# A change to a kernel

A Trainium2 kernel in raw Bass. Each change is traced through the code before it is run; then its result is given, and at the end why.

## The inputs

From the reference program:

~~~python
kernel_name = 'mk_gnn_resnorm_d4_gnn_r64_650d6b'
~~~

The reference program's inputs, by name, type and shape:

~~~text
x: float32 [100000, 48]
src: int32 [25000]
dst: int32 [25000]
edge_attr_40: float32 [25000, 40]
edge_type_8: int32 [25000]
edge_weight: float32 [25000]
edge_weight1: float32 [25000, 1]
node_type_119: int32 [100000]
node_vec: float32 [100000]
L0_gnn_W1: float32 [48, 40]
L0_gnn_b1: float32 [48]
L0_gnn_W2: float32 [48, 48]
L0_gnn_b2: float32 [48]
L0_gnn_emb: float32 [119, 32]
L0_gnn_adaptW: float32 [32, 32]
L0_gnn_gamma: float32 [48]
L0_gnn_beta: float32 [48]
L1_gnn_lap_coefs: float32 [11]
L1_gnn_mf_weights: float32 [1, 11, 1]
L2_gnn_W: float32 [48, 48]
L2_gnn_b: float32 [48]
L3_gnn_weight1: float32 [8, 48, 48]
L3_gnn_weight2: float32 [8, 48, 48]
L3_gnn_bias1: float32 [48]
L3_gnn_bias2: float32 [48]
~~~

## The kernel

This version passes the check below. Parts that the changes do not touch are left out, as marked.

~~~python
from contextlib import ExitStack
import numpy as np
import concourse.bass as bass
from concourse import mybir
from concourse.alu_op_type import AluOpType as ALU
ACT = mybir.ActivationFunctionType
AX = mybir.AxisListType
F32 = mybir.dt.float32
I32 = mybir.dt.int32
I16 = mybir.dt.int16
BF16 = mybir.dt.bfloat16
RMAX = bass.bass_isa.ReduceOp.max
P = 128
N = 100000
E = 25000
D = 48
R = 40
# ... lines 18 to 27 left out
T = 8 * (-(-E // (8 * P)))
EP = T * P
TB = 4
# ... lines 31 to 41 left out
PI = float(np.pi)
# ... lines 43 to 64 left out
def program(nc, a, out):
    with ExitStack() as ctx:
# ... lines 67 to 91 left out
        sink = sb("sink", [P, TB])
# ... lines 93 to 140 left out
        with ExitStack() as ph, nc.Block() as block:
            def tmp(name, shape, dt=F32):
                return ph.enter_context(nc.sbuf_tensor(name, shape, dt))
# ... lines 144 to 194 left out
            def _(pool):
# ... lines 196 to 198 left out
                pool.iota(sink[:, :], pattern=[[0, TB // 2], [P, 2]], base=SINK, channel_multiplier=1,
# ... lines 200 to 217 left out
            def _(dve):
# ... lines 219 to 249 left out
                link(dve.tensor_scalar(cutw[:, :], cutw[:, :], 1.0, 0.5, ALU.add, ALU.mult))
                link(dve.tensor_scalar(dist[:, :], dist[:, :], CUTOFF, None, ALU.is_lt))
                link(dve.tensor_tensor(cutw[:, :], cutw[:, :], dist[:, :], ALU.mult))
# ... lines 253 to 258 left out
                for i in range(1, K):
                    link(dve.tensor_tensor(coef[:, 3, i:i + 1], coef[:, 3, i - 1:i], coef[:, 2, i:i + 1],
                                           ALU.mult))
                link(dve.tensor_copy(coef[:, 4, 0:1], coef[:, 1, 0:1]))
                link(dve.tensor_tensor(coef[:, 4, 1:K + 1], coef[:, 1, 1:K + 1], coef[:, 3, 0:K], ALU.mult))
                jv = jac[:, :].rearrange("p (k i) -> p k i", i=K + 1)
                link(dve.tensor_tensor(jv, jv, coef[:, 4:5, :].to_broadcast([P, K + 1, K + 1]), ALU.mult))
                link(dve.tensor_reduce(qk[:, 0:K + 1], jv, AX.X, ALU.add))
                link(dve.tensor_scalar(qk[:, K + 1:K + 2], qk[:, 0:1], 1.0, None, ALU.add))
# ... lines 268 to 330 left out
        def edge_dmas(pool, xt, aggt, xg, gidx, rows, sidx, s_gi, s_gx, s_rows, s_si, s_add, lead=2):
            def gather(s, u):
                pool.indirect_dma_start(
                    out=xg[:, s, u, :], out_offset=None, in_=xt,
                    in_offset=bass.IndirectOffsetOnAxis(ap=gidx[:, s, u:u + 1], axis=0)).then_inc(s_gx[s], 16)
            def add(s, u):
                pool.indirect_dma_start(
                    out=aggt, out_offset=bass.IndirectOffsetOnAxis(ap=sidx[:, s, u:u + 1], axis=0),
                    in_=rows[:, s, u, :], in_offset=None, compute_op=ALU.add).then_inc(s_add[s], 16)
            def step(q, s):
# ... lines 341 to 346 left out
                for g in range(2):
# ... lines 348 to 350 left out
                    add(s, 2 * g)
                    add(s, 2 * g + 1)
                    if exists(i + lead):
                        if g == 0:
                            pool.wait_ge(s_gi, i + (lead + 1))
# ... lines 356 to 358 left out
            for j in range(lead):
                pool.wait_ge(s_gi, j + 1)
# ... lines 361 to 378 left out
        with ExitStack() as ph, nc.Block() as block:
            def tmp(name, shape, dt=F32):
                return ph.enter_context(nc.sbuf_tensor(name, shape, dt))
# ... lines 382 to 409 left out
            s_gx = [sem(f"l0_target_rows_got{s}") for s in range(2)]
            s_gi = sem("l0_gather_index")
# ... lines 412 to 444 left out
            def _(pool):
# ... lines 446 to 448 left out
                edge_dmas(pool, xz_t.bitcast(F32), agg0_t, xg, gidx, rows, sidx, s_gi, s_gx, s_rows, s_si, s_add)
            @block.scalar
            def _(act):
# ... lines 452 to 460 left out
                def step(q, s):
# ... lines 462 to 464 left out
                    if exists(i + 2):
                        act.wait_ge(s_gx[s], q * 64 + 64)
                        act.nop(nofuse=True)
                        act.copy(gidx[:, s, :], dst_i[:, bass.ds((i + 2) * TB, TB)]).then_inc(s_gi, 1)
# ... lines 469 to 473 left out
                for s in range(2):
                    act.copy(gidx[:, s, :], dst_i[:, s * TB:(s + 1) * TB]).then_inc(s_gi, 1)
# ... lines 476 to 530 left out
            def _(dve):
                STEPS = 5
                n = [0, 0]
                def chain(ins):
                    n[0] += 1
                    ins.then_inc(s_v, 1)
                    dve.wait_ge(s_v, n[1] + n[0])
# ... lines 538 to 544 left out
                def matrices(qj, s):
# ... lines 546 to 552 left out
                    for u in range(TB):
                        ins = dve.scalar_tensor_tensor(out=junk[:, u, :], in0=keys[:, s, u // 2, :],
                                                       scalar=src_f[:, bass.ds(j * TB + u, 1)],
                                                       in1=earlier[:, u % 2, :], op0=ALU.is_equal, op1=ALU.mult,
# ... lines 557 to 559 left out
                    chain(dve.scalar_tensor_tensor(out=rank[:, :], in0=rank[:, :], scalar=1.0, in1=sink[:, :],
                                                   op0=ALU.min, op1=ALU.mult))
# ... lines 562 to 565 left out
                def step(q, s):
# ... lines 567 to 569 left out
                    dve.wait_ge(s_gx[s], q * 64 + 64)
                    dve.wait_ge(s_sum, i + 1)
                    dve.tensor_tensor(wgt[:, :], cutw[:, bass.ds(i * TB, TB)], xg[:, s, :, D], ALU.mult)
# ... lines 573 to 575 left out
                    for u in range(TB):
                        ins = dve.scalar_tensor_tensor(out=junk2[:, u, :], in0=iota_f[:, :],
                                                       scalar=kind_d[:, u:u + 1], in1=logit_p[:, s, u, 0:NEL],
                                                       op0=ALU.is_equal, op1=ALU.mult,
# ... lines 580 to 582 left out
                    for u in range(TB):
                        ins = dve.scalar_tensor_tensor(out=gated[:, u, :], in0=gate_p[:, s, u, 0:D],
                                                       scalar=logit[:, u:u + 1], in1=xg[:, s, u, 0:D],
                                                       op0=ALU.add, op1=ALU.mult)
                    chain(ins)
                    for u in range(TB):
                        ins = dve.tensor_scalar(msg[:, u, 0:D], gated[:, u, :], wgt[:, u:u + 1], None, ALU.mult)
# ... lines 590 to 645 left out
        class Norm:
# ... lines 647 to 661 left out
            def centre(self, dve, c, s, did, need, k):
                need(did(dve.tensor_reduce(self.stat[:, s, 0, :], self.x[:, s, :, :], AX.X, ALU.add)))
                need(did(dve.tensor_scalar(self.stat[:, s, 0, :], self.stat[:, s, 0, :], -1.0 / D, None,
                                           ALU.mult)))
                dve.tensor_tensor(self.x[:, s, :, :], self.x[:, s, :, :],
                                  self.stat[:, s, 0, :].unsqueeze(2).to_broadcast([P, CH, D]),
                                  ALU.add).then_inc(self.s_cent, 1)
            def variance(self, dve, c, s, did, need, k):
                dve.wait_ge(self.s_sq, self.count(c, k))
                need(did(dve.tensor_reduce(self.stat[:, s, 1, :], self.sq[:, s, :, :], AX.X, ALU.add)))
                dve.tensor_scalar(self.stat[:, s, 1, :], self.stat[:, s, 1, :], 1.0 / D, EPS, ALU.mult,
                                  ALU.add).then_inc(self.s_var, 1)
            def scale(self, dve, c, s, did, need, k, out):
                dve.wait_ge(self.s_root, self.count(c, k))
                need(did(dve.reciprocal(self.stat[:, s, 2, :], self.stat[:, s, 2, :])))
                return dve.tensor_tensor(out[:, s, :, :], self.x[:, s, :, :],
                                         self.stat[:, s, 2, :].unsqueeze(2).to_broadcast([P, CH, D]), ALU.mult)
# ... lines 679 to 706 left out
        with ExitStack() as ph, nc.Block() as block:
            def tmp(name, shape, dt=F32):
                return ph.enter_context(nc.sbuf_tensor(name, shape, dt))
# ... lines 710 to 763 left out
                    pool.wait_ge(s_got[h], T // 2 * 16)
                    keep(h, slice((T - (2 - h) * SR) * 2, (T - (1 - h) * SR) * 2))
            @block.scalar
            def _(act):
                act.wait_ge(s_nr, 1)
                act.activation(cj_n[:, :], cj_n[:, :], ACT.Sqrt).then_inc(s_nr, 1)
                def step(q, s):
                    c = q * 2 + s
                    ln.square(act, c, s, 0)
                    if later(c):
                        ln.square(act, c - 1, 1 - s, 1)
                    ln.root(act, c, s, 0)
                    if later(c):
                        ln.root(act, c - 1, 1 - s, 1)
                    act.wait_ge(s_sc, c + 1)
                    for d in range(D):
                        ins = act.activation(x[:, s, :, d], x[:, s, :, d], ACT.Identity,
                                             bias=betab[:, d:d + 1], scale=gammab[:, d:d + 1])
                    ins.then_inc(s_aff, 1)
                chunks(act, step)
                ln.square(act, NC - 1, 1, 1)
                ln.root(act, NC - 1, 1, 1)
            @block.vector
            def _(dve):
                n = [0, 0, 2 * 13]
                did, need = chain_of(dve, s_v, n)
                def again(c, s):
                    dve.wait_ge(s_aff, c + 1)
                    need(did(dve.tensor_tensor(x[:, s, :, :], x[:, s, :, :], xin[:, s, :, 0:D], ALU.add)))
                    dve.sem_inc(s_used, 1)
                    ln.centre(dve, c, s, did, need, 1)
                def finish(c, s):
                    ln.scale(dve, c, s, did, need, 1, sq).then_inc(s_res, 1)
                def step(q, s):
                    c = q * 2 + s
                    if later(q):
                        dve.wait_ge(s_res, c - 1)
                    dve.wait_ge(s_ld[s], loaded(0, q))
                    need(did(dve.tensor_scalar(stat[:, s, 0, :], agg[:, s, :, D], 1e-8, None, ALU.max)))
                    need(did(dve.reciprocal(stat[:, s, 1, :], stat[:, s, 0, :])))
                    need(did(dve.tensor_tensor(x[:, s, :, :], agg[:, s, :, 0:D],
                                               stat[:, s, 1, :].unsqueeze(2).to_broadcast([P, CH, D]),
                                               ALU.mult)))
                    dve.sem_inc(s_aggu, 1)
                    need(did(dve.tensor_tensor(x[:, s, :, :], x[:, s, :, :], xin[:, s, :, 0:D], ALU.add)))
                    if later(q):
                        dve.wait_ge(s_st[s], q * 16)
                    ln.centre(dve, c, s, did, need, 0)
                    if later(c):
                        again(c - 1, 1 - s)
                    ln.variance(dve, c, s, did, need, 0)
                    if later(c):
                        ln.variance(dve, c - 1, 1 - s, did, need, 1)
                    ln.scale(dve, c, s, did, need, 0, x).then_inc(s_sc, 1)
                    if later(c):
                        finish(c - 1, 1 - s)
                dve.wait_ge(s_n, 16)
                need(did(dve.tensor_scalar(cj_n[:, :], indeg_n[:, :], 1.0, None, ALU.max)))
                dve.reciprocal(cj_n[:, :], cj_n[:, :]).then_inc(s_nr, 1)
                need(did(dve.tensor_scalar(indeg_n[:, :], indeg_n[:, :], 1.0, None, ALU.min)))
                need(did(dve.tensor_scalar(none_n[:, :], indeg_n[:, :], -1.0, 1.0, ALU.mult, ALU.add)))
                dve.wait_ge(s_nr, 2)
                need(did(dve.tensor_tensor(dinv_n[:, :], cj_n[:, :], indeg_n[:, :], ALU.mult)))
                chunks(dve, step, n)
                again(NC - 1, 1)
                ln.variance(dve, NC - 1, 1, did, need, 1)
                finish(NC - 1, 1)
                dve.wait_ge(s_kept, T // SR)
        with ExitStack() as ph, nc.Block() as block:
            def tmp(name, shape, dt=F32):
                return ph.enter_context(nc.sbuf_tensor(name, shape, dt))
            def ptmp(name, shape, dt=F32):
                return ph.enter_context(nc.psum_tensor(name, shape, dt))
            TL = T + TB
            TOP = 256
# ... lines 839 to 845 stand in the diff
            key = tmp("key", [P, T])
            ttop = tmp("ttop", [P, TL])
            best = tmp("best", [P, 8])
            order = tmp("order", [P, T + 8])
            live = tmp("live", [P, T + 8])
            eid_f = tmp("eid_f", [P, T + 8])
            eid = tmp("eid", [P, T + 8], I32)
            ebase = tmp("ebase", [P, 1])
            count = tmp("count", [P, 1])
            sizes_f = tmp("sizes_f", [1, 4])
            sizes = tmp("sizes", [1, 4], I32)
            gi = tmp("gi", [P, TL], I32)
            ri = tmp("ri", [P, TL], I32)
            ci = tmp("ci", [P, TL], I32)
            level = tmp("level", [P, 3 * K])
            off = tmp("off", [P, 2])
            qcur = tmp("qcur", [P, 1])
            gidx = tmp("p_gidx", [P, TB], I32)
            sidx_r = tmp("p_sidx_r", [P, TB], I32)
            sidx_y = tmp("p_sidx_y", [P, TB], I32)
            cidx = tmp("p_cidx", [P, TB], I32)
            lidx = tmp("p_lidx", [P, 2, 2], I32)
            lring = tmp("p_lring", [P, 2, 2, 4])
            fidx = tmp("p_fidx", [P, 2, 2], I32)
            fring = tmp("p_fring", [P, 2, 2, D])
            fjunk = tmp("p_fjunk", [P, 2, 2, D])
            fcount = tmp("p_fcount", [P, 2, 2])
            xg = tmp("p_xg", [P, TB, D])
            xc = tmp("p_xc", [P, TB, D])
            dkey = tmp("p_dkey", [P, TB])
            keys = tmp("p_keys", [P, TB, P])
            same = tmp("p_same", [P, TB, GE])
            junk = tmp("p_junk", [P, TB, GE])
            rank = tmp("p_rank", [P, TB])
            msg = tmp("p_msg", [P, TB, D])
            rows_r = tmp("p_rows_r", [P, TB, D])
            rows_y = tmp("p_rows_y", [P, TB, D])
            keys_p = ptmp("keys_p", [P, TB, P])
            sum_p = ptmp("psum_p", [P, TB, 128])
            cnt_p = ptmp("cnt_p", [P, 512])
            s_lv = sem("p_level_constants")
            s_edge = sem("p_edge_table")
            s_cnt = sem("p_count")
            s_cntt = sem("p_count_turned")
            s_nx = sem("p_list_sizes")
            s_ei = sem("p_edge_ids")
            s_li = sem("p_list_index")
            s_lg = [sem(f"p_list_rows{h}") for h in range(2)]
            s_lf = sem("p_list_ring_free")
            s_go = sem("p_level_ready")
            s_q = sem("p_coefficient")
            s_gi = sem("p_gather_index")
            s_gx = sem("p_rows_got")
            s_xc = sem("p_rows_copied")
            s_dk = sem("p_target_keys")
            s_kt = sem("p_keys_turned")
            s_kc = sem("p_keys_copied")
            s_sir = sem("p_power_index")
            s_siy = sem("p_filter_index")
            s_msg = sem("p_messages")
            s_sum = sem("p_sums")
            s_rr = sem("p_power_rows_ready")
            s_ry = sem("p_filter_rows_ready")
            s_addr = sem("p_added_powers")
            s_addy = sem("p_added_filter")
            s_ci = sem("p_clear_index")
            s_cl = sem("p_cleared")
            s_fi = sem("p_flag_index")
            s_fg = [sem(f"p_flag_rows{h}") for h in range(2)]
            s_ff = sem("p_flag_ring_free")
            s_v = sem("p_chain")
            s_root = sem("p_first_weights")
            H2 = 2
            class Levels:
# ... lines 920 to 947 left out
            def _(pool):
                pool.iota(ebase[:, :], pattern=[[0, 1]], base=TOP - EP, channel_multiplier=T,
# ... lines 950 to 963 left out
                def gather(u):
                    pool.indirect_dma_start(
                        out=xg[:, u, :], out_offset=None, in_=pow_t,
                        in_offset=bass.IndirectOffsetOnAxis(ap=gidx[:, u:u + 1], axis=0)).then_inc(s_gx, 16)
                def add(tbl, idx, rows, done, u):
                    pool.indirect_dma_start(
                        out=tbl, out_offset=bass.IndirectOffsetOnAxis(ap=idx[:, u:u + 1], axis=0),
                        in_=rows[:, u, :], in_offset=None, compute_op=ALU.add).then_inc(done, 16)
                lv = Levels(pool, "pool")
                pool.wait_ge(s_edge, 33)
                build(lv.first, 0)
                pool.wait_ge(s_pow, 48 * pieces(y_t, W1))
                pool.wait_ge(s_y, 16 * pieces(y_t, W1))
                def power(k, refine):
                    n, c, m, b = lv.here()
                    pool.wait_ge(s_gi, c + k + 1)
                    pool.nop(nofuse=True)
                    for u in range(TB):
                        gather(u)
                    pool.wait_ge(s_cl, b * 64)
                    pool.nop(nofuse=True)
                    with pool.Fori(0, n) as i:
                        pool.wait_ge(s_xc, c + i + 1)
                        pool.wait_ge(s_gi, c + k + i + 2)
                        pool.nop(nofuse=True)
                        gather(0)
                        gather(1)
                        for g in range(2):
                            if g == 1:
                                gather(2)
                                gather(3)
                            for tbl, idx, rows, done, ready, sent in (
                                    (pow_t, sidx_r, rows_r, s_addr, s_rr, s_sir),
                                    (y_t, sidx_y, rows_y, s_addy, s_ry, s_siy)):
                                if g == 0:
                                    pool.wait_ge(ready, c + i + 1)
                                    pool.wait_ge(sent, c + i + 1)
                                pool.wait_ge(done, (c + i) * 64 + 32 * g)
                                pool.nop(nofuse=True)
                                for u in (2 * g, 2 * g + 1):
                                    add(tbl, idx, rows, done, u)
                    pool.wait_ge(s_gx, (c + k + n + 1) * 64)
                    pool.nop(nofuse=True)
                    with pool.Fori(0, m) as i:
                        pool.wait_ge(s_ci, b + i + 1)
                        pool.nop(nofuse=True)
                        for u in range(TB):
                            if u == GE // P:
                                pool.wait_ge(s_cl, (b + i) * 64 + 32)
                                pool.nop(nofuse=True)
                            pool.indirect_dma_start(
                                out=pow_t, out_offset=bass.IndirectOffsetOnAxis(ap=cidx[:, u:u + 1], axis=0),
                                in_=zeros[:, 0:D], in_offset=None).then_inc(s_cl, 16)
                    lv.passed(n, c, m, b)
                    pool.wait_ge(s_addr, (c + n) * 64)
                    pool.nop(nofuse=True)
                    if refine:
                        with pool.Fori(0, n) as i:
                            for h in range(2):
                                pool.wait_ge(s_fi, (c + i) * 2 + (h + 1))
                                pool.wait_ge(s_ff, (c + i) * 2 + (h + 1))
                                pool.nop(nofuse=True)
                                for u in range(H2):
                                    pool.indirect_dma_start(
                                        out=fring[:, h, u, :], out_offset=None, in_=pow_t,
                                        in_offset=bass.IndirectOffsetOnAxis(ap=fidx[:, h, u:u + 1], axis=0),
                                    ).then_inc(s_fg[h], 16)
                        pool.wait_ge(s_nx, k + 2)
                        build(lv.sizes(), c + n)
                with pool.Fori(0, REFINED) as k:
                    power(k, True)
                with pool.Fori(REFINED, K) as k:
                    power(k, False)
            @block.scalar
            def _(act):
                def build(n, c):
                    with act.Fori(0, n) as i:
                        for h in range(2):
                            act.wait_ge(s_lg[h], (c + i) * (16 * H2))
                            act.nop(nofuse=True)
                            act.copy(lidx[:, h, :], eid[:, bass.ds(i * TB + h * H2, H2)]).then_inc(s_li, 1)
                lv = Levels(act, "act")
                act.wait_ge(s_ei, 1)
                build(lv.first, 0)
                act.wait_ge(s_root, 1)
# ... lines 1049 to 1055 stand in the diff
                    act.wait_ge(s_q, k + 1)
                    with act.Fori(0, n) as i:
                        act.wait_ge(s_kt, c + i + 1)
                        act.wait_ge(s_siy, c + i)
                        act.activation(keys[:, :, :], keys_p[:, :, :], ACT.Copy).then_inc(s_kc, 1)
                        act.wait_ge(s_gx, (c + k + i) * 64 + 64)
                        act.wait_ge(s_msg, c + i)
                        act.nop(nofuse=True)
                        act.copy(xc[:, :, :], xg[:, :, :]).then_inc(s_xc, 1)
                        act.copy(gidx[:, :], gi[:, bass.ds(i * TB + TB, TB)]).then_inc(s_gi, 1)
                        act.wait_ge(s_sum, c + i + 1)
                        act.wait_ge(s_addr, (c + i) * 64)
                        act.activation(rows_r[:, :, :], sum_p[:, :, 0:D], ACT.Copy).then_inc(s_rr, 1)
# ... lines 1069 to 1074 stand in the diff
                        act.copy(cidx[:, :], ci[:, bass.ds(i * TB, TB)]).then_inc(s_ci, 1)
                    lv.passed(n, c, m, b)
                    if refine:
                        with act.Fori(0, n) as i:
                            for h in range(2):
                                act.wait_ge(s_fg[h], (c + i) * (16 * H2))
                                act.nop(nofuse=True)
                                act.copy(fidx[:, h, :], ri[:, bass.ds(i * TB + h * H2, H2)]).then_inc(s_fi, 1)
                        act.wait_ge(s_nx, k + 2)
                        new = lv.sizes()
                        act.wait_ge(s_ei, k + 2)
                        build(new, c + n)
                with act.Fori(0, REFINED) as k:
                    power(k, True)
                with act.Fori(REFINED, K) as k:
                    power(k, False)
            @block.tensor
            def _(pe):
                pe.wait_ge(s_cnt, 1)
                pe.transpose(cnt_p[0:1, 0:P], count[:, 0:1], ident[:, :]).then_inc(s_cntt, 1)
                lv = Levels(pe, "pe")
                def power(k, refine):
                    n, c, m, b = lv.here()
                    with pe.Fori(0, n) as i:
                        pe.wait_ge(s_dk, c + i + 1)
                        pe.wait_ge(s_kc, c + i)
                        pe.nop(nofuse=True)
                        for u in range(TB):
                            ins = pe.transpose(keys_p[:, u, :], dkey[:, u:u + 1].to_broadcast([P, P]), ident[:, :])
                        ins.then_inc(s_kt, 1)
                        pe.wait_ge(s_msg, c + i + 1)
                        pe.wait_ge(s_ry, c + i)
                        pe.nop(nofuse=True)
                        group_sums(pe, sum_p, same, msg).then_inc(s_sum, 1)
                    lv.passed(n, c, m, b)
                    if refine:
                        pe.wait_ge(s_cnt, k + 2)
                        pe.nop(nofuse=True)
                        pe.transpose(cnt_p[0:1, 0:P], count[:, 0:1], ident[:, :]).then_inc(s_cntt, 1)
                        pe.wait_ge(s_nx, k + 2)
                        lv.sizes()
                with pe.Fori(0, REFINED) as k:
                    power(k, True)
                with pe.Fori(REFINED, K) as k:
                    power(k, False)
            @block.vector
            def _(dve):
                mark = dve.alloc_register("dve_mark")
                dve.reg_mov(mark, 0)
                here = [dve.snap(mark), 0]
                def chain(ins):
                    here[1] += 1
                    ins.then_inc(s_v, 1)
                    dve.wait_ge(s_v, here[0] + here[1])
                def settle(extra=0):
                    dve.reg_mov(mark, here[0] + (here[1] + extra))
                def resume():
                    here[0], here[1] = dve.snap(mark), 0
                def size_and_sort(k):
                    chain(dve.tensor_scalar(live[:, 0:T], key[:, :], 0.5, None, ALU.is_gt))
                    dve.tensor_reduce(count[:, :], live[:, 0:T], AX.X, ALU.add).then_inc(s_cnt, 1)
                    dve.wait_ge(s_cntt, k + 1)
                    dve.nop(nofuse=True)
                    chain(dve.tensor_reduce(sizes_f[:, 0:1], cnt_p[0:1, 0:P], AX.X, ALU.max))
                    chain(dve.tensor_scalar(sizes_f[:, 0:1], sizes_f[:, 0:1], 3.0, None, ALU.add))
                    chain(dve.tensor_copy(sizes[:, 0:1], sizes_f[:, 0:1]))
                    chain(dve.tensor_scalar(sizes[:, 0:1], sizes[:, 0:1], 2, None, ALU.logical_shift_right))
                    chain(dve.tensor_copy(sizes_f[:, 0:1], sizes[:, 0:1]))
                    chain(dve.tensor_scalar(sizes_f[:, 0:1], sizes_f[:, 0:1], 1.0, None, ALU.max))
                    chain(dve.tensor_scalar(sizes_f[:, 1:2], sizes_f[:, 0:1], 1.0, None, ALU.add))
                    chain(dve.tensor_copy(sizes[:, :], sizes_f[:, :]))
                    chain(dve.tensor_scalar(sizes[:, 1:2], sizes[:, 1:2], 1, None, ALU.logical_shift_right))
                    dve.sem_inc(s_nx, 1)
                    rounds = dve.value_load(sizes[0:1, 1:2], min_val=1, max_val=(NB + 1) // 2)
                    settle()
                    with dve.Fori(0, rounds) as r:
                        resume()
                        chain(dve.max(best[:, :], key[:, :]))
                        dve.tensor_copy(order[:, bass.ds(r * 8, 8)], best[:, :])
                        chain(dve.match_replace(key[:, :], best[:, :], key[:, :], 0.0))
                        settle()
                    resume()
                    chain(dve.tensor_scalar(live[:, :], order[:, :], 1.0, None, ALU.min))
                    chain(dve.tensor_scalar(eid_f[:, :], order[:, :], -1.0, ebase[:, 0:1], ALU.mult, ALU.add))
                    chain(dve.tensor_tensor(eid_f[:, :], eid_f[:, :], live[:, :], ALU.mult))
                    chain(dve.tensor_scalar(eid[:, :], eid_f[:, :], float(EP), None, ALU.add))
                    dve.sem_inc(s_ei, 1)
                def build(n, c):
                    flat = lst[:, :, :].rearrange("p t c -> p (t c)")
                    with dve.Fori(0, n) as i:
                        for h in range(2):
                            dve.wait_ge(s_lg[h], (c + i) * (16 * H2) + 16 * H2)
                            dve.nop(nofuse=True)
                            ins = dve.tensor_copy(flat[:, bass.ds(i * (4 * TB) + h * (4 * H2), 4 * H2)],
                                                  lring[:, h, :, :].rearrange("p t c -> p (t c)"))
                            ins.then_inc(s_lf, 1)
                    dve.wait_ge(s_lf, (c + n) * 2 + 2)
                    dve.nop(nofuse=True)
                dve.wait_ge(s_lv, 18)
                dve.sem_inc(s_lf, 2)
                dve.sem_inc(s_ff, 2)
                dve.tensor_copy(edge[:, :, 0], src_f[:, :])
                dve.tensor_copy(edge[:, :, 1], dst_f[:, :])
                dve.tensor_copy(edge[:, :, 2], srows[:, :, 0])
                dve.memset(order[:, :], 0.0)
                chain(dve.memset(filler[:, :], 0.0))
                dve.memset(sizes_f[:, :], 1.0)
                dve.memset(filler[:, 0:1], float(SPARE_SRC))
# ... lines 1183 to 1193 stand in the diff
                settle()
                lv = Levels(dve, "dve")
                build(lv.first, 0)
                resume()
                dve.reciprocal(w_k[:, :], lst[:, :, 2]).then_inc(s_root, 1)
                dve.wait_ge(s_root, 2)
# ... lines 1200 to 1212 stand in the diff
                        resume()
                        dve.wait_ge(s_kt, c + i)
                        chain(dve.tensor_copy(dkey[:, :], lst[:, bass.ds(i * TB, TB), 1]))
                        dve.sem_inc(s_dk, 1)
                        dve.wait_ge(s_kc, c + i + 1)
                        dve.wait_ge(s_sum, c + i)
                        for u in range(TB):
                            kg = keys[:, 2 * (u // 2):2 * (u // 2) + 2, :].rearrange("p a b -> p (a b)")
                            dve.tensor_scalar(same[:, u, :], kg, dkey[:, u:u + 1], None, ALU.is_equal)
                        for u in range(TB):
                            kg = keys[:, 2 * (u // 2):2 * (u // 2) + 2, :].rearrange("p a b -> p (a b)")
                            ins = dve.scalar_tensor_tensor(out=junk[:, u, :], in0=kg, scalar=dkey[:, u:u + 1],
                                                           in1=earlier[:, u % 2, :], op0=ALU.is_equal,
                                                           op1=ALU.mult, accum_out=rank[:, u:u + 1])
                        chain(ins)
                        chain(dve.scalar_tensor_tensor(out=rank[:, :], in0=rank[:, :], scalar=1.0, in1=sink[:, :],
                                                   op0=ALU.min, op1=ALU.mult))
                        chain(dve.tensor_tensor(rank[:, :], rank[:, :], dkey[:, :], ALU.max))
                        dve.nop(nofuse=True)
                        chain(dve.tensor_copy(own_dst[:, bass.ds(i * TB, TB)], rank[:, :]))
                        dve.wait_ge(s_xc, c + i + 1)
                        dve.nop(nofuse=True)
                        ins = dve.tensor_tensor(msg[:, :, :], xc[:, :, :],
                                                w_k[:, bass.ds(i * TB, TB)].unsqueeze(2).to_broadcast([P, TB, D]),
                                                ALU.mult)
                        chain(ins)
                        dve.sem_inc(s_msg, 1)
                        dve.wait_ge(s_addr, (c + i) * 64)
                        dve.nop(nofuse=True)
                        dve.tensor_scalar(sidx_r[:, :], rank[:, :], off[:, 1:2], None, ALU.add).then_inc(s_sir, 1)
                        dve.wait_ge(s_addy, (c + i) * 64)
                        dve.nop(nofuse=True)
# ... lines 1245 to 1256 stand in the diff
                            for h in range(2):
                                dve.wait_ge(s_fg[h], (c + i) * (16 * H2) + 16 * H2)
                                for u in range(H2):
                                    ins = dve.tensor_scalar(fjunk[:, h, u, :], fring[:, h, u, :], 0.0, 0.0,
                                                            ALU.is_equal, ALU.add, accum_out=fcount[:, h, u:u + 1])
                                chain(ins)
                                dve.sem_inc(s_ff, 1)
                                chain(dve.tensor_copy(zero_in[:, bass.ds(i * TB + h * H2, H2)], fcount[:, h, :]))
                            settle()
                        resume()
                        chain(dve.scalar_tensor_tensor(out=key[:, :], in0=zero_in[:, 0:T], scalar=D - 0.5,
                                                       in1=ttop[:, 0:T], op0=ALU.is_lt, op1=ALU.mult))
                        dve.nop(nofuse=True)
                        chain(dve.tensor_scalar(sizes_f[:, 2:3], sizes_f[:, 0:1],
                                                level[0:1, bass.ds(k + 2 * K, 1)], 1.0, ALU.mult, ALU.max))
                        size_and_sort(k + 1)
                        build(lv.sizes(), c + n)
                        chain(dve.reciprocal(w_k[:, :], lst[:, :, 2]))
                        settle()
                with dve.Fori(0, REFINED) as k:
                    power(k, True)
                with dve.Fori(REFINED, K) as k:
                    power(k, False)
        with ExitStack() as ph, nc.Block() as block:
            def tmp(name, shape, dt=F32):
                return ph.enter_context(nc.sbuf_tensor(name, shape, dt))
            xin = tmp("d1_x", [P, 2, CH, D])
            yin = tmp("d1_y", [P, 2, CH, D])
            x = tmp("d1_sum", [P, 2, CH, D])
            own = tmp("d1_own", [P, 2, CH, D])
            sq = tmp("d1_sq", [P, 2, CH, D])
            stat = tmp("d1_stat", [P, 2, 3, CH])
            ln = Norm(x, sq, stat, 1)
            s_st = [sem(f"d1_stored{s}") for s in range(2)]
            s_used = sem("d1_inputs_used")
            s_res = sem("d1_result")
            s_v = sem("d1_chain")
            @block.sync
            def _(sp):
                stream(sp, [(x1_t, D, xin, s_used, 0), (y_t, D, yin, s_used, 0)], [(x2_t, D, sq), (agg2_t, D, own)],
                       s_res, s_st)
            @block.scalar
            def _(act):
                def step(q, s):
                    c = q * 2 + s
                    if later(c):
                        ln.root(act, c - 1, 1 - s, 0)
                    ln.square(act, c, s, 0)
                chunks(act, step)
                ln.root(act, NC - 1, 1, 0)
            @block.vector
            def _(dve):
                n = [0, 0, 2 * 7]
                did, need = chain_of(dve, s_v, n)
                def finish(q, s):
                    need(did(ln.scale(dve, q * 2 + s, s, did, need, 0, sq)))
                    dve.tensor_tensor(
                        own[:, s, :, :], sq[:, s, :, :],
                        none_n[:, bass.ds((q * 2 + s) * CH, CH)].unsqueeze(2).to_broadcast([P, CH, D]),
                        ALU.mult).then_inc(s_res, 1)
                def step(q, s):
                    c = q * 2 + s
                    if later(q):
                        dve.wait_ge(s_res, c - 1)
                    dve.wait_ge(s_ld[s], loaded(1, q))
                    need(did(dve.tensor_tensor(
                        yin[:, s, :, :], yin[:, s, :, :],
                        dinv_n[:, bass.ds(c * CH, CH)].unsqueeze(2).to_broadcast([P, CH, D]), ALU.mult)))
                    need(did(dve.scalar_tensor_tensor(
                        out=x[:, s, :, :].rearrange("p f d -> p (f d)"),
                        in0=xin[:, s, :, :].rearrange("p f d -> p (f d)"), scalar=qk[:, K + 1:K + 2],
                        in1=yin[:, s, :, :].rearrange("p f d -> p (f d)"), op0=ALU.mult, op1=ALU.add)))
                    dve.sem_inc(s_used, 1)
                    if later(c):
# ... lines 1331 to 1340 left out
        with ExitStack() as ph, nc.Block() as block:
            def tmp(name, shape, dt=F32):
                return ph.enter_context(nc.sbuf_tensor(name, shape, dt))
# ... lines 1344 to 1354 left out
            s_gx = [sem(f"e2_rows_got{s}") for s in range(2)]
            s_gi = sem("e2_gather_index")
# ... lines 1357 to 1379 left out
            def _(pool):
                edge_dmas(pool, x2_t, agg2_t, xg, gidx, rows, sidx, s_gi, s_gx, s_rows, s_si, s_add)
            @block.scalar
            def _(act):
                def step(q, s):
                    i = q * 2 + s
                    if exists(i + 2):
                        act.wait_ge(s_gx[s], q * 64 + 64)
                        act.nop(nofuse=True)
                        act.copy(gidx[:, s, :], src_i[:, bass.ds((i + 2) * TB, TB)]).then_inc(s_gi, 1)
# ... lines 1390 to 1394 left out
                for s in range(2):
                    act.copy(gidx[:, s, :], src_i[:, s * TB:(s + 1) * TB]).then_inc(s_gi, 1)
# ... lines 1397 to 1414 left out
            def _(dve):
                STEPS = 3
                n = [0, 0]
                def chain(ins):
                    n[0] += 1
                    ins.then_inc(s_v, 1)
                    dve.wait_ge(s_v, n[1] + n[0])
                def matrices(qj, s):
# ... lines 1423 to 1429 left out
                    for u in range(TB):
                        ins = dve.scalar_tensor_tensor(out=junk[:, u, :], in0=keys[:, s, u // 2, :],
                                                       scalar=dst_f[:, bass.ds(j * TB + u, 1)],
                                                       in1=earlier[:, u % 2, :], op0=ALU.is_equal, op1=ALU.mult,
# ... lines 1434 to 1436 left out
                    chain(dve.scalar_tensor_tensor(out=rank[:, :], in0=rank[:, :], scalar=1.0, in1=sink[:, :],
                                                   op0=ALU.min, op1=ALU.mult))
# ... lines 1439 to 1444 left out
                def step(q, s):
                    i = q * 2 + s
                    dve.wait_ge(s_gx[s], q * 64 + 64)
                    dve.wait_ge(s_sum, i + 1)
                    for u in range(TB):
                        ins = dve.tensor_scalar(
                            msg[:, u, :], xg[:, s, u, :],
                            srows[:, bass.ds(i * TB + u, 1), 1:2].rearrange("p a b -> p (a b)"), None, ALU.mult)
# ... lines 1453 to 1470 left out
        with ExitStack() as ph, nc.Block() as block:
            def tmp(name, shape, dt=F32):
                return ph.enter_context(nc.sbuf_tensor(name, shape, dt))
# ... lines 1474 to 1543 left out
            def _(dve):
                n = [0, 0, 2 * 4]
                did, need = chain_of(dve, s_v, n)
                def scaled(q, s):
                    dve.wait_ge(s_ld[s], loaded(2, q))
                    dve.tensor_tensor(
                        agg[:, s, :, :], agg[:, s, :, :],
                        cj_n[:, bass.ds((q * 2 + s) * CH, CH)].unsqueeze(2).to_broadcast([P, CH, D]),
                        ALU.mult).then_inc(s_h, 1)
                def step(q, s):
# ... lines 1554 to 1558 left out
                    for g in range(NG):
                        dve.wait_ge(s_hw, c * NG + (g + 1))
                        grp = slice(8 * g, 8 * g + 8)
                        ins = dve.scalar_tensor_tensor(
                            out=x[:, s, grp, :].rearrange("p f d -> p (f d)"),
                            in0=hw_p[:, g, 0:8 * D], scalar=0.0,
                            in1=xin[:, s, grp, :].rearrange("p f d -> p (f d)"), op0=ALU.max, op1=ALU.add)
# ... lines 1566 to 1577 left out
        with ExitStack() as ph, nc.Block() as block:
            def tmp(name, shape, dt=F32):
                return ph.enter_context(nc.sbuf_tensor(name, shape, dt))
# ... lines 1581 to 1602 left out
            s_gx = [sem(f"e3_rows_got{s}") for s in range(2)]
            s_gi = sem("e3_gather_index")
# ... lines 1605 to 1631 left out
            def _(pool):
                pool.wait_ge(s_agg3, 16 * pieces(agg3_t, FILL))
                edge_dmas(pool, x3_t, agg3_t, xg, gidx, rows, sidx, s_gi, s_gx, s_rows, s_si, s_add, lead=3)
            @block.scalar
            def _(act):
# ... lines 1637 to 1647 left out
                def step(q, s):
                    i = q * 2 + s
                    if exists(i + 3):
                        act.nop(nofuse=True)
                        act.copy(gidx[:, 1 - s, :], src_i[:, bass.ds((i + 3) * TB, TB)]).then_inc(s_gi, 1)
# ... lines 1653 to 1656 left out
                for s in range(2):
                    act.copy(gidx[:, s, :], src_i[:, s * TB:(s + 1) * TB]).then_inc(s_gi, 1)
# ... lines 1659 to 1661 left out
                act.copy(gidx[:, 0, :], src_i[:, 2 * TB:3 * TB]).then_inc(s_gi, 1)
# ... lines 1663 to 1670 left out
            def _(pe):
                def turn(q, j, s):
                    pe.wait_ge(s_gx[s], q * 64 + 64)
# ... lines 1674 to 1718 left out
            def _(dve):
                STEPS = 4
                n = [0, 0]
                def chain(ins):
                    n[0] += 1
                    ins.then_inc(s_v, 1)
                    dve.wait_ge(s_v, n[1] + n[0])
# ... lines 1726 to 1740 left out
                def masks(qj, s):
# ... lines 1742 to 1745 left out
                    for b in range(NJ):
                        dve.wait_ge(s_hr, j * NJ + (b + 1))
                        ins = dve.scalar_tensor_tensor(out=hm[:, s, b, :], in0=rel[:, s, :], scalar=relc[:, b:b + 1],
                                                       in1=hr[:, b, :], op0=ALU.is_equal, op1=ALU.mult)
                    ins.then_inc(s_hm, 1)
                def step(q, s):
# ... lines 1752 to 1757 left out
                    for u in range(TB):
                        ins = dve.tensor_scalar(msg[:, u, :], m_p[:, s, u, 0:D], norm[:, bass.ds(i * TB + u, 1)],
                                                None, ALU.mult)
# ... lines 1761 to 1772 left out
                    dve.tensor_reduce(rows[:, s, :, :],
                                      sum_p[:, :, 0:3 * D].rearrange("p t (k d) -> p t d k", k=3), AX.X,
                                      ALU.add).then_inc(s_rows, 1)
# ... lines 1776 to 1793 left out
        with ExitStack() as ph, nc.Block() as block:
            def tmp(name, shape, dt=F32):
                return ph.enter_context(nc.sbuf_tensor(name, shape, dt))
# ... lines 1797 to 1819 left out
            def _(dve):
# ... lines 1821 to 1824 left out
                def step(q, s):
# ... lines 1826 to 1829 left out
                    need(did(dve.scalar_tensor_tensor(
                        out=x[:, s, :, :].rearrange("p f d -> p (f d)"),
                        in0=agg[:, s, :, :].rearrange("p f d -> p (f d)"), scalar=0.0,
                        in1=xin[:, s, :, :].rearrange("p f d -> p (f d)"), op0=ALU.max, op1=ALU.add)))
# ... lines 1834 to 1846 left out
def arrange(inputs):
# ... lines 1848 to 1875 left out
    return {
# ... lines 1877 to 1892 left out
        "level": np.array([[v * NP for k in range(K) for v in (power_table(k), power_table(k + 1))]
                           + [float(k > 0) for k in range(K)]], f32),
# ... lines 1895 to 1907 left out
~~~

## The check

Each version is built for the chip and then run in the instruction-level simulator with its race detector on. The run must end, and the outputs must be finite and agree with the reference within bounds. A version can fail by a data race, a semaphore race, a deadlock, NaN or inf, wrong values, a read of memory that it has not written, or a refusal by the build. The simulator fills memory that was never written with NaN and refuses most reads of bytes that still belong to an earlier tile. The race detector takes semaphore waits and drains, with what follows from them, as order. Queue order serves between TensorE's matmuls and transposes, except in the row-tile case below; on another engine it does not order a compute instruction's write after an earlier compute instruction's read, whatever the distance. It also counts as data races, when nothing orders them, two engines on one PSUM bank and 32-partition quadrant, reads included; two matmuls from different row tiles of one tiling mode into one bank and quadrant; and two Pool instructions in which different Q7 cores both read or both write the same 16 partitions, the cores being counted from each operand's start partition. A wait on an engine's compute instruction covers its earlier compute instructions. Most reads of SBUF or PSUM bytes last written under another tensor's name are refused, padding included.

## Change 1, to the kernel above

~~~diff
--- before.py
+++ after.py
@@ -839,7 +839,6 @@
             edge = tmp("edge", [P, T, 4])
             filler = tmp("filler", [1, 4])
             lst = tmp("list", [P, TL, 4])
-            prev_dst = tmp("prev_dst", [P, TL])
             own_dst = tmp("own_dst", [P, TL])
             w_k = tmp("w_k", [P, TL])
             zero_in = tmp("zero_in", [P, TL])
@@ -1049,7 +1048,8 @@
                 act.activation(w_k[:, :], w_k[:, :], ACT.Sqrt).then_inc(s_root, 1)
                 def power(k, refine):
                     n, c, m, b = lv.here()
-                    act.wait_ge(s_go, k + 1)
+                    act.wait_ge(s_go, k * 2 + 1)
+                    act.wait_ge(s_gx, (c + k) * 64)
                     act.nop(nofuse=True)
                     act.copy(qcur[:, :], qk[:, bass.ds(k + 1, 1)]).then_inc(s_q, 1)
                     act.copy(gidx[:, :], gi[:, 0:TB]).then_inc(s_gi, 1)
@@ -1069,6 +1069,7 @@
                         act.wait_ge(s_addy, (c + i) * 64)
                         act.activation(rows_y[:, :, :], sum_p[:, :, 0:D], ACT.Copy,
                                        scale=qcur[:, 0:1]).then_inc(s_ry, 1)
+                    act.wait_ge(s_go, k * 2 + 2)
                     with act.Fori(0, m) as i:
                         act.wait_ge(s_cl, (b + i) * 64)
                         act.nop(nofuse=True)
@@ -1183,11 +1184,10 @@
                 dve.memset(filler[:, 1:2], float(SPARE_DST))
                 dve.memset(filler[:, 2:3], 1.0)
                 dve.memset(lst[:, :, :], 1.0)
-                dve.memset(prev_dst[:, :], 0.0)
                 dve.memset(own_dst[:, :], 0.0)
                 chain(dve.tensor_scalar(key[:, :], edge[:, :, 3], -1.0, float(TOP), ALU.mult, ALU.add))
                 dve.sem_inc(s_edge, 1)
-                dve.tensor_copy(prev_dst[:, 0:TB], sink[:, :])
+                dve.tensor_copy(own_dst[:, 0:TB], sink[:, :])
                 chain(dve.tensor_scalar(live[:, 0:T], edge[:, :, 2], 1.0, None, ALU.min))
                 chain(dve.tensor_tensor(key[:, :], key[:, :], live[:, 0:T], ALU.mult))
                 size_and_sort(0)
@@ -1200,13 +1200,21 @@
                 def power(k, refine):
                     n, c, m, b = lv.here()
                     resume()
+                    dve.wait_ge(s_siy, c)
+                    dve.wait_ge(s_kt, c)
+                    dve.nop(nofuse=True)
                     chain(dve.tensor_copy(off[:, :], level[:, bass.ds(k * 2, 2)]))
-                    dve.tensor_scalar(gi[:, :], lst[:, :, 0], off[:, 0:1], None, ALU.add)
-                    dve.tensor_scalar(ri[:, :], lst[:, :, 0], off[:, 1:2], None, ALU.add)
-                    dve.tensor_scalar(ci[:, :], prev_dst[:, :], off[:, 0:1], None, ALU.add)
-                    dve.tensor_scalar(ttop[:, :], lst[:, :, 3], -1.0, float(TOP), ALU.mult, ALU.add)
-                    dve.memset(zero_in[:, :], float(D))
-                    chain(dve.tensor_copy(dkey[:, :], lst[:, 0:TB, 1]))
+                    dve.wait_ge(s_gi, c + k)
+                    dve.nop(nofuse=True)
+                    dve.tensor_scalar(gi[:, :], lst[:, :, 0], off[:, 0:1], None, ALU.add).then_inc(s_go, 1)
+                    dve.tensor_copy(dkey[:, :], lst[:, 0:TB, 1])
+                    dve.wait_ge(s_ci, b)
+                    dve.nop(nofuse=True)
+                    chain(dve.tensor_scalar(ci[:, :], own_dst[:, :], off[:, 0:1], None, ALU.add))
+                    if refine:
+                        dve.tensor_scalar(ri[:, :], lst[:, :, 0], off[:, 1:2], None, ALU.add)
+                        dve.tensor_scalar(ttop[:, :], lst[:, :, 3], -1.0, float(TOP), ALU.mult, ALU.add)
+                        chain(dve.memset(zero_in[:, :], float(D)))
                     dve.sem_inc(s_go, 1)
                     settle()
                     with dve.Fori(0, n) as i:
@@ -1245,12 +1253,6 @@
                         dve.tensor_copy(sidx_y[:, :], rank[:, :]).then_inc(s_siy, 1)
                         settle()
                     lv.passed(n, c, m, b)
-                    dve.wait_ge(s_cl, (b + m) * 64)
-                    dve.nop(nofuse=True)
-                    resume()
-                    chain(dve.tensor_copy(prev_dst[:, :], own_dst[:, :]))
-                    dve.nop(nofuse=True)
-                    settle()
                     if refine:
                         with dve.Fori(0, n) as i:
                             resume()
~~~

### Trace

1. The hunks in order.
- `prev_dst` [P, TL] is dropped from SBUF.
- ACT, start of a power: `s_go` target becomes `k * 2 + 1`, and `s_gx >= (c + k) * 64` is added before `qcur` and `gidx` are written.
- ACT, after the edge loop: a wait on `s_go >= k * 2 + 2` before `ci` is read.
- DVE setup: the `prev_dst` memset goes, and `sink` is copied into `own_dst[:, 0:TB]`.
- DVE, start of a power: waits on `s_siy`, `s_kt`, `s_gi` and `s_ci`; `gi` increments `s_go` itself; `ci` comes from `own_dst`; `ri`, `ttop` and `zero_in` are written only if `refine`.
- DVE, end of a power: the wait on `s_cl >= (b + m) * 64` and the chained copy to `prev_dst` are removed.

2. Values of `ci`. Before power 0 `own_dst` holds zeros with `sink` in columns 0 to TB-1, as `prev_dst` did. The memset is covered by `chain(dve.tensor_scalar(key...` before the sink copy, and that copy by the later `live` chain. In power k, `ci` is computed before the loop overwrites `own_dst`, so it sees power k-1's targets. It is chained, so the loop's `own_dst` write follows the read. The values equal the old ones; no byte is read unwritten.

3. Does `s_go` count right? Power 0: `gi` gives 1, `sem_inc` gives 2. Power 1: 3 and 4. Power K-1: 2K-1 and 2K. ACT waits 1, 2, 3, 4 in that order. The second increment follows the `ci` chain wait (or the `zero_in` one), which covers the earlier `gi`, so the two increments of a power cannot swap. Each threshold has one increment that can meet it.

4. The DVE rewrite of `off`. Readers are `gi`, `ri`, `ci` and `sidx_r`. The first three are covered by chains. `sidx_r` is not chained, but `sidx_y` follows it on DVE and increments `s_siy` once per trip. With n = 3 in power 0, power 1 has c = 3 and `dve.wait_ge(s_siy, c)` needs the third one, which covers every `sidx_r`.

5. The rewrite of `gi`. ACT reads it once at the start and once per trip, so after power 0 with n = 3 `s_gi` is 4. DVE in power 1 waits for c + k = 3 + 1 = 4. The last ACT read is included.

6. The rewrite of `dkey`: PE reads it in the transposes, and `s_kt >= c` waits for all of them. DVE's own readers precede chained instructions. The new copy is unchained, yet the following `ci` chain covers it before the loop's copy writes `dkey` again.

7. The rewrite of `ci`: ACT's reads increment `s_ci` once per clear trip, and Pool's `s_ci >= b + i + 1` shows that b counts those trips. `dve.wait_ge(s_ci, b)` therefore covers all reads of the previous power.

8. ACT's start of power k+1 no longer sits behind `s_cl >= (b + m) * 64`. Is the old `gidx` still in use? Gathers number 4 at the start plus 4 per trip: for n = 3, 16 gathers give 256. ACT waits (3 + 1) * 64 = 256, the full count, so all have landed; the Trainium skill's DMA page says only the full increment means that.

9. Is `qcur` still being read by the last `rows_y` activation when ACT overwrites it? Queue order does not order that pair here. `s_gi` does not help, as the last `gidx` copy precedes `rows_y`. In Pool's loop, `gather(2)` and `gather(3)` with g = 1 come after `pool.wait_ge(ready, c + i + 1)` for `s_ry`. Thus 256 on `s_gx` needs gathers issued after the last `rows_y` finished, and the added wait orders the write.

10. `ri`, `ttop`, `zero_in`: all readers stand under `if refine`. ACT's `ri` reads lead through `s_fi`, Pool's flag gather and `s_fg` to DVE, so the next refined write is ordered. DVE's own readers of the other two are chained. In a refined power ACT reads `ri` after `s_go` reaches 2k + 2, which follows the chained writes.

11. The removed `s_cl` wait also delayed power k+1's first gathers until power k's clears had landed. Now they may overlap in `pow_t`. The clears hit `off[:, 0:1]`, table k; the gathers read table k+1, by the `level` row `power_table(k), power_table(k + 1)`. Printed code already overlaps gathers of one table with adds to the next. Before gathering, Pool waits `s_addr >= (c + n) * 64`, and before the next adds `s_cl >= b * 64`. `cidx` is rewritten only after `s_cl >= (b + i) * 64`.

12. Chain bookkeeping: the removed block had a resume and settle pair. Every loop trip ends in `settle()`, and the next user, the flag loop or the next `power`, starts with `resume()`. At the start of a power two or three chains are counted before `settle()`. The register stays right.

13. Deadlock: DVE in power k+1 waits `s_gi` and `s_ci` from ACT's power k. ACT's clear loop there needs `s_go` 2k + 2, already sent before the loop, and Pool's clears, which need only `s_gx` and `s_ci`. ACT's next start needs only the early increment. No cycle closes.

14. End of the block: after the last power nobody in the printed lines waits for the last clears, which DVE did before. Could `cidx` be reused while a clear reads it? The last `y_t` adds have no full-count `s_addy` wait either, though they read `rows_y`; but the old `s_cl` wait came after them, so it may have had some part. What the block's exit drains is not in printed lines, and the Trainium skill does not say. This remains open and no failure follows from it.

15. Weighing: the riskiest new access is ACT's early rewrite of `qcur` and `gidx`, closed by `act.wait_ge(s_gx, (c + k) * 64)` with Pool's `s_ry` wait before `gather(2)`. All other moved writes have matching waits. The residue is the unwaited final clears, a possible race at block exit. The forecast is that it passes.

Verdict before the run: it passes the check (chance of passing: 77 in 100).

### Result

The version passed the check.

## Why change 1 passed

A near version failed with a data race:

~~~text
RaceCondition: Single-core race (core 0)
WRITE(off) without proper synchronization with prior op READ(off) which is DVE instruction #3177, but this WRITE is only synchronized with DVE instructions through #3176.
Prior Instruction I-4821 : DVE TensorScalarPtr out=[dt.int32@p_sidx_r_set:[[4, 128], [1, 4]]] in=[dt.float32@p_rank_set:[[4, 128], [1, 4]], dt.float32@off_set+1:[[2, 128], [1, 1]]] op0=AluOpType.add reverse0=False op1=AluOpType.bypass reverse1=False apply_transpose=False is_tensor_scalar_addr=False is_scalar_tensor_tensor=False is_tensor_tensor_scan=False negate_second_output=False  update:S[p_power_index]++1
[cut]
~~~

From that version to this one:

~~~diff
--- before.py
+++ after.py
@@ -1201,4 +1201,7 @@
                     n, c, m, b = lv.here()
                     resume()
+                    dve.wait_ge(s_siy, c)
+                    dve.wait_ge(s_kt, c)
+                    dve.nop(nofuse=True)
                     chain(dve.tensor_copy(off[:, :], level[:, bass.ds(k * 2, 2)]))
                     dve.wait_ge(s_gi, c + k)
~~~

The tightest place is DVE's rewrite of `off` at the start of a power. The previous power's `sidx_r` read `off[:, 1:2]` and incremented `s_sir`, and DVE waits on no `s_sir`. In the kernel before the change, the chained `prev_dst` copy after the loop covered that read. The change removes this block.

`dve.wait_ge(s_siy, c)` closes the gap. `sidx_y` follows `sidx_r` on DVE and increments `s_siy` once per trip, and `c` counts all earlier trips. The check states the deciding rule: outside TensorE, queue order does not order a compute instruction's write after an earlier compute instruction's read, and a wait on an engine's compute instruction covers its earlier compute instructions.

The near version lacks the three added lines. Its message names exactly this pair: the write of `off` against READ(off) in DVE instruction #3177, whose output is `p_sidx_r`, with cover only through #3176. The trigger is likely a power without `refine`, because the flag loop's chains would otherwise cover the read.

The `s_kt` line is not what the message tests. It looks redundant: ACT's last `gidx` copy comes after its own `s_kt` wait, and DVE waits for that copy's `s_gi`. Dropping it alone was not run.

On a chip. No chip run of this version is shown, and a pass in the simulator leaves that open.

The trace in hindsight. The forecast was right. Step 4 decided it: it named the unchained `sidx_r` and the `s_siy` count that covers it. Its 3, and the 4 and 256 of steps 5 and 8, recount correctly.

Three side statements are false but harmless. Step 12: "Every loop trip ends in `settle()`"; the trips in `build` do not, though they hold no chain. Step 13: clears "need only `s_gx` and `s_ci`"; they also wait `s_cl` at `(b + i) * 64 + 32`. Step 13: "ACT's next start needs only the early increment"; it also waits `s_gx` at `(c + k) * 64`. Neither wait closes a cycle.

Step 14's doubt about block exit rested on unprinted lines; the pass settles it for the checker only.

To carry over. When a block with a chained instruction is removed, list the earlier unchained reads on that engine which its wait covered, and check that each buffer's next write has another wait reaching them on every path, here also the powers without `refine`.
